# A change to a kernel

A Trainium2 kernel in raw Bass. Each change is traced through the code before it is run; then its result is given, and at the end why.

## The inputs

The reference program's inputs, by name, type and shape:

~~~text
x: float32 [128, 32, 128]
itok_B_0_15: int32 [128]
itok_B_0_8: int32 [128]
L0_cond_weights: float32 [16, 128, 128]
L0_cond_b: float32 [16, 128]
L0_ffn_w_router: float32 [16, 128]
L0_ffn_gate_up_proj: float32 [16, 128, 512]
L0_ffn_down_proj: float32 [16, 256, 128]
L0_ffn_w_gate: float32 [256, 128]
L0_ffn_w_up: float32 [256, 128]
L0_ffn_w_down: float32 [128, 256]
L1_cond_W1: float32 [10, 128, 32]
L1_cond_b1: float32 [10, 32]
L1_cond_W2: float32 [10, 32, 128]
L1_cond_b2: float32 [10, 128]
L1_cond_gamma: float32 [10, 128]
L1_cond_beta: float32 [10, 128]
L1_ffn_router_w: float32 [128, 8]
L1_ffn_w1: float32 [8, 128, 512]
L1_ffn_b1: float32 [8, 512]
L1_ffn_w2: float32 [8, 512, 128]
L1_ffn_b2: float32 [8, 128]
L1_ffn_sw1: float32 [128, 512]
L1_ffn_sb1: float32 [512]
L1_ffn_sw2: float32 [512, 128]
L1_ffn_sb2: float32 [128]
~~~

## The kernel

This version passes the check below. Parts that the changes do not touch are left out, as marked.

~~~python
import concourse.bass as bass
from concourse import mybir
from contextlib import ExitStack
def adaln_moe_two_layers(
    nc: bass.Bass,
    x: bass.AP,
    subj: bass.AP,
    lang: bass.AP,
    c0_w: bass.AP,
    c0_b: bass.AP,
    f0_router: bass.AP,
    f0_gate_up: bass.AP,
# ... lines 13 to 31 left out
    out: bass.AP,
):
# ... lines 34 to 39 stand in the diff
    ds = bass.ds
    P = 128
    T, H = x.shape
    B = subj.shape[1]
    S = T // B
    NSUB = c0_w.shape[0]
    E0, _, F0x2 = f0_gate_up.shape
    F0 = F0x2 // 2
    C0 = F0 // P
    NLANG = c1_b2.shape[0]
    A = c1_w1.shape[1] // NLANG
    E1, _, F1 = f1_w1.shape
    C1 = F1 // P
    TOP_K = 2
    CAP = min(max(4, -(-TOP_K * 5 * T // (4 * E1))), T)
# ... lines 55 to 58 left out
    NT = T // P
    G = 4
    NG = NT // G
    GB = G * P // S
    GP = G * P
    QB = P // S
    NBLK = NT + E0 - 1
    NBLKP = -(-NBLK // 4) * 4
    U = 2
    UP = U * P
    GPE = CAP // UP
    NQ = E1 * GPE
# ... lines 71 to 73 left out
    HID = NLANG * A
    NCH = -(-HID // P)
    TAIL = HID - (NCH - 1) * P
    LASTK = TAIL + NLANG
    KROWS = [P] * (NCH - 1) + [LASTK]
    assert CAP % UP == 0 and TAIL % 32 == 0 and NG % 2 == 0 and E1 % 2 == 0 and GPE % 2 == 1
    rows0 = nc.dram_tensor("rows0", (NBLKP * P, ROW), fp32).ap()
    back0 = nc.dram_tensor("back0", (T, H), fp32).ap()
    rows1 = nc.dram_tensor("rows1", (E1 * CAP, ROW), fp32).ap()
    back1 = nc.dram_tensor("back1", (TOP_K * T, H), fp32).ap()
    x_g = x.rearrange("(g i p) h -> g p i h", p=P, i=G)
    out_g = out.rearrange("(g i p) h -> g p i h", p=P, i=G)
    back0_g = back0.rearrange("(g i p) h -> g p i h", p=P, i=G)
# ... lines 87 to 90 left out
    with ctx:
        def sb(name, shape, dt=fp32):
            return ctx.enter_context(nc.sbuf_tensor(name, shape, dt))
        def sem(name):
            return ctx.enter_context(nc.semaphore(name))
        acc = sb("acc", [P, NT, H])
        featT = sb("featT", [P, T])
        disp = sb("disp", [P, NT, ROW])
        c0w = sb("c0w", [P, NSUB * H])
        w_gu = sb("w_gu", [P, E0 * F0x2])
        w_dn = sb("w_dn", [P, E0 * C0 * H])
        shg = sb("shg", [P, F0])
        shu = sb("shu", [P, F0])
        shd = sb("shd", [P, C0, H])
        rt0 = sb("rt0", [P, E0])
        rt1 = sb("rt1", [P, E1])
# ... lines 107 to 113 stand in the diff
        sw2 = sb("sw2", [P, C1, H])
# ... lines 115 to 125 stand in the diff
        GX = 4 * F1
        grp_x = [w_gu[:, GX + k * U * ROW:GX + (k + 1) * U * ROW].rearrange("p (u r) -> p u r", r=ROW)
                 for k in range(NX)]
# ... lines 129 to 134 stand in the diff
        blk_y = [sb(f"blk_y{s}", [P, H]) for s in range(4)]
        blk_i = [sb(f"blk_i{s}", [P, 1], i32) for s in range(4)]
# ... lines 137 to 143 left out
        ident = sb("ident", [P, P])
# ... lines 145 to 147 left out
        subjI = sb("subjI", [NSUB, B], i32)
        langI = sb("langI", [NLANG, B], i32)
# ... lines 150 to 157 stand in the diff
        c0bT = sb("c0bT", [P, B])
        gamT = sb("gamT", [P, B])
        betT = sb("betT", [P, B])
        RT = NT // 4
# ... lines 162 to 170 left out
        before = sb("before", [P, E1], bf16)
# ... lines 172 to 184 left out
        padF = sb("padF", [P, E0])
        endE = sb("endE", [P, E0])
        ones_f = sb("ones_f", [P, E0])
# ... lines 188 to 195 stand in the diff
        rstd = [sb(f"rstd{k}", [P, G]) for k in range(2)]
        nmr = [sb(f"nmr{k}", [P, G]) for k in range(2)]
        epsc = sb("epsc", [P, 1])
        PS = [ctx.enter_context(nc.psum_tensor(f"PS{i}", [P, 512], fp32)) for i in range(8)]
        x_ld = [sem(f"x_ld{g}") for g in range(NG)]
        ld_small = sem("ld_small")
        ld_c0w = sem("ld_c0w")
        ld_tab = sem("ld_tab")
# ... lines 204 to 206 left out
        ld_l1 = sem("ld_l1")
        zero0 = sem("zero0")
        zero1 = sem("zero1")
        poolk = sem("poolk")
        dch = sem("dch")
        dve_ready = sem("dve_ready")
        pe_tab = sem("pe_tab")
# ... lines 214 to 230 left out
        blocks0 = sem("blocks0")
# ... lines 232 to 249 left out
        e_ix = sem("e_ix")
        y0_ld = [sem(f"y0_ld{k}") for k in range(4)]
# ... lines 252 to 257 stand in the diff
        b_var = sem("b_var")
        b_std = sem("b_std")
# ... lines 260 to 278 left out
        s_dn = sem("s_dn")
        s_ac = sem("s_ac")
# ... lines 281 to 288 stand in the diff
        q_oc = sem("q_oc")
        q_ix = sem("q_ix")
# ... lines 291 to 296 left out
        mm = nc.tensor.matmul
        def at(ap, i):
            return ap[i] if isinstance(i, int) else ap[ds(i, 1)].squeeze(0)
        def tile(buf, i):
# ... lines 301 to 310 stand in the diff
            for g in range(1, NG):
                sp.dma_start(acc[:, g * G:(g + 1) * G, :], x_g[g]).then_inc(x_ld[g], 16)
# ... lines 313 to 319 stand in the diff
                             zrow[:, 0:zw]).then_inc(zero0, 16)
            sp.dma_start(w_gu[:, :].rearrange("p (e f) -> p e f", e=E0),
# ... lines 322 to 330 left out
            sp.wait_ge(dve_ready, 1)
            sp.dma_start(a_w1[:, 0:HID], c1_w1).then_inc(ld_l1, 16)
            for c in range(NCH - 1):
                sp.dma_start(a_w2[:, c, :], c1_w2[c * P:(c + 1) * P, :]).then_inc(ld_l1, 16)
                sp.dma_start(a_b1[:, c:c + 1], c1_b1[c * P:(c + 1) * P, :]).then_inc(ld_l1, 16)
            c = NCH - 1
            sp.dma_start(a_w2[0:TAIL, c, :], c1_w2[c * P:HID, :]).then_inc(ld_l1, 16)
            sp.dma_start(a_w2[TAIL:LASTK, c, :], c1_b2).then_inc(ld_l1, 16)
            sp.dma_start(a_b1[0:TAIL, c:c + 1], c1_b1[c * P:HID, :]).then_inc(ld_l1, 16)
            sp.dma_start(sw1[:, :], f1_sh_w1).then_inc(ld_l1, 16)
            sp.dma_start(sw2[:, :, :], f1_sh_w2.rearrange("(c p) h -> p c h", p=P)).then_inc(ld_l1, 16)
            sp.dma_start(sb1[:, :], f1_sh_b1).then_inc(ld_l1, 16)
            sp.dma_start(sb2[:, :], f1_sh_b2.partition_broadcast(P)).then_inc(ld_l1, 16)
            def load_block(j, s, first=False):
# ... lines 345 to 347 left out
                sp.dma_start(blk_x[s][:, :], at(rows0_b, j)).then_inc(bx_ld[s], 16)
# ... lines 349 to 351 left out
            with sp.Fori(0, NBLKP // 4 - 1) as it:
                for s in range(4):
                    load_block(it * 4 + (4 + s), s)
            for s in range(4):
                sp.wait_ge(by_st[s], 16 * (NBLKP // 4))
# ... lines 357 to 377 stand in the diff
            for m in range(NX):
                load_group(m, m, first=True)
# ... lines 380 to 389 stand in the diff
                sp.wait_ge(gy_st[k], 16 * U * (NQ // 2))
            for g in range(NG):
                for k in range(TOP_K):
                    sp.dma_start(back[k][g], back1_g[k, g]).then_inc(fy_ld[g], 16)
            for g in range(NG):
                sp.wait_ge(f_ac, g + 1)
                sp.dma_start(out_g[g], acc[:, g * G:(g + 1) * G, :]).then_inc(o_st, 16)
            sp.wait_ge(o_st, 16 * NG)
# ... lines 398 to 412 stand in the diff
            gp.memset(rst1[:, :].rearrange("p (e i) -> p e i", i=RT)[:, :, 0:1], 0.0).then_inc(poolk, 1)
            gp.iota(rowI[:, :], pattern=[[1, 1]], base=0, channel_multiplier=1).then_inc(poolk, 1)
            gp.iota(codes[:, :], pattern=[[-P, NT]], base=FAR, channel_multiplier=-1,
                    allow_small_or_imprecise_dtypes=True).then_inc(poolk, 1)
            gp.iota(revE[:, :], pattern=[[-1, E0]], base=E0, channel_multiplier=0,
                    allow_small_or_imprecise_dtypes=True).then_inc(poolk, 1)
            gp.iota(baseE[:, :], pattern=[[CAP, E1]], base=-DROP, channel_multiplier=0,
                    allow_small_or_imprecise_dtypes=True).then_inc(poolk, 1)
            gp.iota(jrow[:, :], pattern=[[P, NBLKP]], base=0, channel_multiplier=0,
# ... lines 422 to 428 stand in the diff
            pool.wait_ge(poolk, 19)
            gp.tensor_copy(disp[:, :, H:ROW], codes[:, :].unsqueeze(2)).then_inc(codes0, 1)
            pool.wait_ge(zero0, 16 * (NBLKP // 4))
# ... lines 432 to 440 left out
            with pool.Fori(0, NBLKP // 4) as it:
                for s in range(4):
                    pool.wait_ge(e_oc, it * 4 + (s + 1))
# ... lines 444 to 477 left out
        def _(eng):
            sc = nc.scalar
            def cp(dst, src):
                return sc.activation(dst, src, ACT.Copy)
# ... lines 482 to 505 left out
            for n in range(NG):
                for c in range(C0):
                    eng.wait_ge(pe_gu, 2 * C0 * n + 2 * c + 1)
                    if n >= 1:
                        eng.wait_ge(act_done, C0 * (n - 1) + c + 1)
# ... lines 511 to 515 left out
            def copy_xT(j, k):
                eng.wait_ge(e_xt, j + 1)
                cp(blk_xT[k][:, :], PS[5 + k][:, 0:P]).then_inc(e_xc, 1)
            def silu(j, k):
                eng.wait_ge(e_gu, j + 1)
                sc.activation(blk_s[k][:, :], PS[k][:, 0:F0], ACT.Silu).then_inc(e_sl, 1)
            def copy_aT(j, k):
                eng.wait_ge(e_ta, j + 1)
                cp(blk_aT[k][:, :], PS[2 + k][:, 0:F0]).then_inc(e_at, 1)
# ... lines 525 to 536 left out
            for j in range(NBLKP - 4, NBLKP):
                act_stage(j, j % 2, last=j == NBLKP - 1)
            copy_aT(NBLKP - 1, (NBLKP - 1) % 2)
# ... lines 540 to 546 stand in the diff
                   PS[6][:, :].rearrange("p (i h) -> p i h", h=H)).then_inc(b_tk, 1)
            def shared1_silu(n):
                for c in range(C1):
                    eng.wait_ge(s_gu, C1 * n + c + 1)
                    eng.wait_ge(b_w2, NG)
                    if n >= 2:
                        eng.wait_ge(s_dn, n - 1)
# ... lines 554 to 556 left out
            for n in range(NG + 2):
                if n + 1 < NG:
                    copy_x1(n + 1)
                if n < NG:
                    for c in range(NCH):
                        eng.wait_ge(b_w1, NCH * n + c + 1)
                        if n >= 2:
                            eng.wait_ge(b_w2, n - 1)
                        sc.activation(act[n % 2][0:KROWS[c], c, :], PS[1 + c][0:KROWS[c], :], ACT.Relu,
                                      bias=a_b1[0:KROWS[c], c:c + 1]).then_inc(b_rl, 1)
                if 1 <= n < NG + 1:
                    k = (n - 1) % 2
                    eng.wait_ge(b_var, n)
# ... lines 570 to 572 left out
                if 1 <= n < NG + 1:
                    eng.wait_ge(b_nb, n)
# ... lines 575 to 580 left out
            eng.wait_ge(ex_in, 1)
            sc.activation(t1[:, 0:NT * E1], t1[:, 0:NT * E1], ACT.Exp).then_inc(ex_out, 1)
            eng.preload_act_table(ACT.Silu)
            for n in range(1, NG):
# ... lines 585 to 608 stand in the diff
                    ins = sc.activation(back[1][g][:, i, :], back[1][g][:, i, :], ACT.Copy,
                                        scale=wk[:, 1, g * G + i:g * G + i + 1])
                ins.then_inc(f_sc, 1)
        @block.vector
        def _(dve):
            v = nc.vector
            chain = [0]
            def link(ins):
                chain[0] += 1
                ins.then_inc(dch, 1)
# ... lines 619 to 625 stand in the diff
            dve.wait_ge(poolk, 19)
            link(v.tensor_copy(rowF[:, :], rowI[:, :]))
            link(v.tensor_scalar(other[:, :], colL[:, :], rowF[0:NLANG, :], -BIG, ALU.not_equal, ALU.mult))
            dve.wait_ge(ld_tab, 16 * 7)
# ... lines 630 to 632 left out
            v.engine_nop().then_inc(dve_ready, 1)
            dve.wait_ge(pe_tab, 1)
# ... lines 635 to 650 left out
            for n in range(NG + 1):
                if n >= 1:
                    m = n - 1
                    dve.wait_ge(pe_ht, n)
                    v.tensor_tensor(featT[:, m * GP:n * GP].rearrange("p (b s) -> p b s", s=S),
                                    PS[5][:, :].rearrange("p (b s) -> p b s", s=S),
                                    bc(c0bT[:, m * GB:n * GB].unsqueeze(2), [P, GB, S]),
                                    ALU.add).then_inc(hT_done, 1)
# ... lines 659 to 663 left out
                if n >= 1:
                    dve.wait_ge(pe_l, n)
                    v.tensor_copy(lg[:, m * G * E0:n * G * E0], PS[6][:, 0:G * E0]).then_inc(lg_done, 1)
# ... lines 667 to 669 left out
            def glu0(n):
                for c in range(C0):
                    dve.wait_ge(sil_done, C0 * n + c + 1)
                    dve.wait_ge(pe_gu, 2 * C0 * n + 2 * c + 2)
                    if n >= 2:
                        dve.wait_ge(pe_dn, n - 1)
                    v.tensor_tensor(act[n % 2][:, c, :], PS[2 * c + 1][:, :], sil[:, c, :],
                                    ALU.mult).then_inc(act_done, 1)
            def add0(n):
                dve.wait_ge(pe_dn, n + 1)
                a = acc[:, n * G:(n + 1) * G, :]
                v.tensor_tensor(a, a, PS[4][:, :].rearrange("p (i h) -> p i h", h=H), ALU.add).then_inc(acc0, 1)
# ... lines 682 to 694 left out
            link(v.tensor_tensor(t3[:, :], t3[:, :], mask[:, :], ALU.mult))
            link(v.tensor_reduce(slotF[:, 0, :], by_t(t3[:, :], NT), AX.X, ALU.add))
            v.tensor_copy(slot[:, 0, :], slotF[:, 0, :]).then_inc(slots0, 1)
# ... lines 698 to 705 stand in the diff
                add0(n - 1)
            def index(j, s, turn, first=False):
                dve.wait_ge(bx_ld[s], turn * 16 + 16)
                if not first:
                    dve.wait_ge(by_st[s], turn * 16)
                v.tensor_scalar(blk_i[s][:, :], blk_x[s][:, H:ROW], -1.0, float(FAR), ALU.mult,
                                ALU.add).then_inc(e_ix, 1)
            def glu(j, k):
                dve.wait_ge(e_sl, j + 1)
                v.tensor_tensor(blk_a[k][:, :], PS[k][:, F0:F0x2], blk_s[k][:, :], ALU.mult).then_inc(e_ac, 1)
# ... lines 716 to 728 left out
            for j in range(NBLKP - 2, NBLKP):
                result(j, j % 4)
            dve.wait_ge(acc0, NG)
# ... lines 732 to 738 stand in the diff
                cols = slice(k * WE + i0 * E1, k * WE + (i0 + n) * E1)
                link(v.scalar_tensor_tensor(out=keep[:, cols], in0=pos, scalar=float(CAP), in1=mask[:, cols],
                                            op0=ALU.is_lt, op1=ALU.mult))
# ... lines 742 to 747 left out
                v.tensor_scalar(slot[:, k, i0:i0 + n], slotF[:, k, i0:i0 + n], float(DROP), None,
                                ALU.add).then_inc(slots1, 1)
            def first_choices(r):
                cols = slice(r * RT * E1, (r + 1) * RT * E1)
# ... lines 752 to 754 left out
            def first_slots(r):
# ... lines 756 to 758 left out
                    link(v.tensor_copy(before[:, :], last))
# ... lines 760 to 768 stand in the diff
                    first_slots((n - 3) * G // RT - 1)
                if 1 <= n < NG + 1:
# ... lines 771 to 773 left out
                    dve.wait_ge(x1_done, n)
# ... lines 775 to 784 left out
                if 2 <= n < NG + 2:
# ... lines 786 to 790 left out
                    v.tensor_tensor(f3, f3, bc(betT[:, g * GB:(g + 1) * GB].unsqueeze(2), [P, GB, S]),
                                    ALU.add).then_inc(b_xn, 1)
                if 1 <= n < NG + 1:
                    dve.wait_ge(b_std, n)
                    link(v.reciprocal(rstd[k][:, :], rstd[k][:, :]))
                    v.scalar_tensor_tensor(out=nmr[k][:, :], in0=mv[:, :, 0], scalar=-1.0, in1=rstd[k][:, :],
                                           op0=ALU.mult, op1=ALU.mult).then_inc(b_nb, 1)
# ... lines 798 to 811 left out
            v.tensor_tensor(te(t1[:, 0:WE], E1), te(lg[:, 0:WE], E1), bc(m1[:, :].unsqueeze(2), L3),
                            ALU.subtract).then_inc(ex_in, 1)
# ... lines 814 to 843 left out
            def q_index(k, turn):
# ... lines 845 to 870 stand in the diff
                    t = g * G + i
                    ins = v.scalar_tensor_tensor(out=acc[:, t, :], in0=back[0][g][:, i, :], scalar=wk[:, 0, t:t + 1],
                                                 in1=acc[:, t, :], op0=ALU.mult, op1=ALU.add)
                link(ins)
                dve.wait_ge(f_sc, g + 1)
                a = acc[:, g * G:(g + 1) * G, :]
                v.tensor_tensor(a, a, back[1][g], ALU.add).then_inc(f_ac, 1)
        @block.tensor
# ... lines 879 to 890 stand in the diff
                    pe.wait_ge(xT_done, n)
# ... lines 892 to 898 stand in the diff
                if n >= 1:
# ... lines 900 to 908 left out
                if n < NG:
# ... lines 910 to 912 left out
                    _, offs = nc.values_load_multi_w_load_instructions(
                        w0off[0:1, n * GB:(n + 1) * GB], engines=(mybir.EngineType.PE,), min_val=0,
                        max_val=(NSUB - 1) * H, skip_runtime_bounds_check_because="subjects are under NSUB")
# ... lines 916 to 957 left out
            mm(PS[5][:, :], ones_b[:, :], seen[:, :], start=False, stop=True).then_inc(pe_rank0, 1)
# ... lines 959 to 962 left out
            def x_tr(j, s, turn, k):
                pe.wait_ge(bx_ld[s], turn * 16 + 16)
                tr(PS[5 + k][:, 0:P], blk_x[s][:, 0:H]).then_inc(e_xt, 1)
            def gate_up(j, k, off):
                pe.wait_ge(e_xc, j + 1)
                mm(PS[k][:, :], blk_xT[k][:, :], w_gu[:, ds(off, F0x2)], start=True, stop=True).then_inc(e_gu, 1)
            def a_tr(j, k):
                pe.wait_ge(e_ac, j + 1)
                for c in range(C0):
                    last = tr(tile(PS[2 + k], c), tile(blk_a[k], c))
                last.then_inc(e_ta, 1)
            def down(j, k, off, first=False):
                pe.wait_ge(e_at, j + 1)
                if not first:
                    pe.wait_ge(e_oc, j - 1)
                for c in range(C0):
# ... lines 979 to 1029 stand in the diff
            WE = NT * E1
            def rank1(r):
                cols = slice(r * RT * E1, (r + 1) * RT * E1)
# ... lines 1033 to 1041 left out
            def shared1_up(n):
                for c in range(C1):
                    if n >= 1:
# ... lines 1045 to 1067 stand in the diff
                    rank1((n - 3) * G // RT - 1)
                if 1 <= n < NG + 1:
                    m = n - 1
                    pe.wait_ge(b_rl, NCH * n)
# ... lines 1072 to 1101 left out
            def shared1_down(n):
                pe.wait_ge(s_sl, C1 * (n + 1))
                if n >= 1:
                    pe.wait_ge(s_ac, n)
                for i in range(G):
                    for c in range(C1):
                        last = mm(tile(PS[4], i), tile(act[n % 2][:, c, :], i), sw2[:, c, :],
                                  start=c == 0, stop=c == C1 - 1)
                last.then_inc(s_dn, 1)
            shared1_down(0)
# ... lines 1112 to 1123 stand in the diff
            shared1_down(NG - 1)
            def q_tr(k, turn):
                pe.wait_ge(gx_ld[k], turn * 16 + 16)
                for u in range(U):
                    last = tr(tile(PS[0], u), grp_x[k][:, u, 0:H])
# ... lines 1129 to 1136 stand in the diff
                pe.wait_ge(q_sl, q * C1 + C1)
                if not first:
                    pe.wait_ge(q_oc, q - 1)
                for u in range(U):
                    for c in range(C1):
                        last = mm(PS[5 + k][:, u * P:(u + 1) * P], act[k][:, c, u * P:(u + 1) * P],
# ... lines 1143 to 1166 stand in the diff
def kernel(**inputs):
    import numpy as np
# ... lines 1169 to 1175 left out
    nl, _, na = lw1.shape
# ... lines 1177 to 1213 left out
~~~

## The check

Each version is built for the chip and then run in the instruction-level simulator with its race detector on. The run must end, and the outputs must be finite and agree with the reference within bounds. A version can fail by a data race, a semaphore race, a deadlock, NaN or inf, wrong values, a read of memory that it has not written, or a refusal by the build. The simulator fills memory that was never written with NaN and refuses most reads of bytes that still belong to an earlier tile.

## Change 1, to the kernel above

~~~diff
--- before.py
+++ after.py
@@ -34,6 +34,7 @@
     fp32 = mybir.dt.float32
     bf16 = mybir.dt.bfloat16
     i32 = mybir.dt.int32
+    fp32r = mybir.dt.float32r
     ALU = mybir.AluOpType
     ACT = mybir.ActivationFunctionType
     AX = mybir.AxisListType
@@ -107,7 +108,9 @@
         c0bs = sb("c0bs", [NSUB, H])
         gam = sb("gam", [NLANG, H])
         bet = sb("bet", [NLANG, H])
-        a_w1 = sb("a_w1", [P, (NCH - 1) * P + LASTK])
+        a_w1 = sb("a_w1", [P, NCH * P])
+        a_w1h = sb("a_w1h", [P, NCH * P], fp32r)
+        a_w1l = sb("a_w1l", [P, NCH * P], fp32r)
         a_w2 = sb("a_w2", [P, NCH, H])
         a_b1 = sb("a_b1", [P, NCH])
         sw1 = sb("sw1", [P, F1])
@@ -115,11 +118,13 @@
         sb1 = sb("sb1", [P, C1])
         sb2 = sb("sb2", [P, H])
         xT = [sb(f"xT{k}", [P, GP]) for k in range(2)]
+        xh = [sb(f"xh{k}", [P, GP], fp32r) for k in range(2)]
+        xl = [sb(f"xl{k}", [P, GP], fp32r) for k in range(2)]
         condS = sb("condS", [P, G, H])
         act = [sb(f"act{k}", [P, C1, GP]) for k in range(2)]
         sil = sb("sil", [P, C0, GP])
-        y0g = [sb(f"y0g{k}", [P, G, H]) for k in range(4)]
-        nrm = [sb(f"nrm{k}", [P, G, H]) for k in range(2)]
+        y0g = [w_dn[:, k * GP:(k + 1) * GP].rearrange("p (i h) -> p i h", h=H) for k in range(4)]
+        nrm = [c0w[:, k * GP:(k + 1) * GP].rearrange("p (i h) -> p i h", h=H) for k in range(2)]
         w1r = [w_gu[:, k * F1:(k + 1) * F1] for k in range(2)]
         w2r = [w_gu[:, (2 + k) * F1:(3 + k) * F1].rearrange("p (c h) -> p c h", c=C1) for k in range(2)]
         NX = GPE
@@ -129,6 +134,8 @@
         FX = GX + NX * U * ROW
         back = [[a[:, o + g * GP:o + (g + 1) * GP].rearrange("p (i h) -> p i h", h=H) for g in range(NG)]
                 for a, o in ((w_dn, 0), (w_gu, FX))]
+        w1h = [sb(f"w1h{k}", [P, F1], fp32r) for k in range(2)]
+        w1l = [sb(f"w1l{k}", [P, F1], fp32r) for k in range(2)]
         b1r = [sb(f"b1r{k}", [P, C1]) for k in range(2)]
         b2r = [sb(f"b2r{k}", [P, H]) for k in range(2)]
         blk_x = [sb(f"blk_x{s}", [P, ROW]) for s in range(4)]
@@ -150,8 +157,8 @@
         w0off = sb("w0off", [1, B], i32)
         rowI = sb("rowI", [P, 1], i32)
         rowF = sb("rowF", [P, 1])
-        colL = sb("colL", [NLANG, HID + NLANG])
-        other = sb("other", [NLANG, HID + NLANG], bf16)
+        colL = sb("colL", [NLANG, NCH * P])
+        other = sb("other", [NLANG, NCH * P], bf16)
         hot0 = sb("hot0", [NSUB, B])
         hot1 = sb("hot1", [NLANG, B])
         hot1b = sb("hot1b", [NLANG, B], bf16)
@@ -188,8 +195,7 @@
         jrow = sb("jrow", [1, NBLKP])
         cmpj = sb("cmpj", [1, NBLKP, E0 - 1])
         bexp = sb("bexp", [1, NBLKP])
-        guo = sb("guo", [1, NBLKP], i32)
-        dno = sb("dno", [1, NBLKP], i32)
+        w_at = sb("w_at", [1, NBLKP + 2, 2], i32)
         cnt1 = sb("cnt1", [P, E1])
         bn6 = sb("bn6", [P, G, 6])
         mv = sb("mv", [P, G, 2])
@@ -252,6 +258,8 @@
         x1_done = sem("x1_done")
         b_xt = sem("b_xt")
         b_xc = sem("b_xc")
+        b_xl = sem("b_xl")
+        b_ws = sem("b_ws")
         b_w1 = sem("b_w1")
         b_rl = sem("b_rl")
         b_w2 = sem("b_w2")
@@ -281,8 +289,11 @@
         gx_ld = [sem(f"gx_ld{k}") for k in range(NX)]
         gy_st = [sem(f"gy_st{k}") for k in range(2)]
         w_ld = [sem(f"w_ld{k}") for k in range(2)]
+        wb_ld = [sem(f"wb_ld{k}") for k in range(2)]
         q_xt = sem("q_xt")
         q_xc = sem("q_xc")
+        q_xl = sem("q_xl")
+        w_sp = sem("w_sp")
         q_gu = sem("q_gu")
         q_sl = sem("q_sl")
         q_dn = sem("q_dn")
@@ -301,10 +312,10 @@
             return buf[:, i * P:(i + 1) * P]
         @block.sync
         def _(sp):
+            sp.dma_start(acc[:, 0:G, :], x_g[0]).then_inc(x_ld[0], 16)
             sp.dma_start(w0off[:, :], subj).then_inc(ld_small, 16)
             sp.dma_start(subjI[:, :], subj.partition_broadcast(NSUB)).then_inc(ld_tab, 16)
             sp.dma_start(langI[:, :], lang.partition_broadcast(NLANG)).then_inc(ld_tab, 16)
-            sp.dma_start(acc[:, 0:G, :], x_g[0]).then_inc(x_ld[0], 16)
             for dst, src in ((c0bs[:, :], c0_b), (gam[:, :], c1_gamma), (bet[:, :], c1_beta),
                              (rt0[:, :], f0_router), (rt1[:, :], f1_router)):
                 sp.dma_start(dst, src).then_inc(ld_tab, 16)
@@ -313,7 +324,7 @@
             sp.dma_start(shg[:, :], f0_sh_gate).then_inc(ld_sh0, 16)
             sp.dma_start(shu[:, :], f0_sh_up).then_inc(ld_sh0, 16)
             sp.dma_start(shd[:, :, :], f0_sh_down.rearrange("(c p) h -> p c h", p=P)).then_inc(ld_sh0, 16)
-            sp.wait_ge(poolk, 1)
+            sp.wait_ge(poolk, 3)
             zw = ROW * 4
             for r in range(0, NBLKP * P, P * 4):
                 sp.dma_start(rows0[r:r + P * 4, :].rearrange("(p a) r -> p (a r)", p=P),
@@ -357,21 +368,25 @@
             for g in range(NG):
                 if g >= 4:
                     sp.wait_ge(x1_done, g - 3)
-                sp.dma_start(y0g[g % 4][:, :, :], back0_g[g]).then_inc(y0_ld[g % 4], 16)
-            def load_weights(e, k, free_at=None):
+                sp.dma_start(y0g[g % 4], back0_g[g]).then_inc(y0_ld[g % 4], 16)
+            def load_weights(e, k, split=None):
+                if split is not None:
+                    sp.wait_ge(w_sp, split)
+                sp.dma_start(w1r[k], at(f1_w1, e)).then_inc(w_ld[k], 16)
+            def load_rest(e, k, free_at=None):
                 if free_at is not None:
                     sp.wait_ge(q_oc, free_at)
-                sp.dma_start(w1r[k], at(f1_w1, e)).then_inc(w_ld[k], 16)
-                sp.dma_start(w2r[k], at(f1_w2, e).rearrange("(c p) h -> p c h", p=P)).then_inc(w_ld[k], 16)
-                sp.dma_start(b1r[k][:, :], at(f1_b1, e)).then_inc(w_ld[k], 16)
-                sp.dma_start(b2r[k][:, :], f1_b2[ds(e, 1), :].partition_broadcast(P)).then_inc(w_ld[k], 16)
+                sp.dma_start(w2r[k], at(f1_w2, e).rearrange("(c p) h -> p c h", p=P)).then_inc(wb_ld[k], 16)
+                sp.dma_start(b1r[k][:, :], at(f1_b1, e)).then_inc(wb_ld[k], 16)
+                sp.dma_start(b2r[k][:, :], f1_b2[ds(e, 1), :].partition_broadcast(P)).then_inc(wb_ld[k], 16)
             def load_group(m, k, first=False):
                 if not first:
                     sp.wait_ge(q_xt, m - (NX - 1))
                     sp.wait_ge(q_ix, m - (NX - 1))
                 sp.dma_start(grp_x[k], at(rows1_q, m)).then_inc(gx_ld[k], 16)
-            load_weights(0, 0)
-            load_weights(1, 1)
+            for e in range(2):
+                load_weights(e, e)
+                load_rest(e, e)
             for k in range(TOP_K):
                 for h in range(2):
                     sp.wait_ge(sc1[k][h], 16 * (NT // 2))
@@ -380,10 +395,13 @@
             with sp.Fori(0, E1 // 2 - 1) as it:
                 for u in range(2 * GPE):
                     load_group(it * (2 * GPE) + (NX + u), u % NX)
+                    if u == 0:
+                        load_weights(it * 2 + 2, 0, it * 2 + 1)
                     if u == GPE:
-                        load_weights(it * 2 + 2, 0, it * (2 * GPE) + GPE)
+                        load_rest(it * 2 + 2, 0, it * (2 * GPE) + GPE)
+                        load_weights(it * 2 + 3, 1, it * 2 + 2)
                     if u == 2 * GPE - 1:
-                        load_weights(it * 2 + 3, 1, it * (2 * GPE) + 2 * GPE)
+                        load_rest(it * 2 + 3, 1, it * (2 * GPE) + 2 * GPE)
             for m in range(NX + (E1 // 2 - 1) * 2 * GPE, NQ):
                 load_group(m, m % NX)
             for k in range(2):
@@ -398,15 +416,16 @@
         @block.gpsimd
         def _(pool):
             gp = nc.gpsimd
+            gp.memset(ident[:, :], 0.0).then_inc(poolk, 1)
+            pool.wait_ge(poolk, 1)
+            gp.affine_select(out=ident[:, :], in_=ident[:, :], compare_op=ALU.not_equal, fill=1.0,
+                             base=0, pattern=[[-1, P]], channel_multiplier=1).then_inc(poolk, 1)
             gp.memset(zrow[:, :], 0.0).then_inc(poolk, 1)
-            gp.memset(ident[:, :], 0.0).then_inc(poolk, 1)
             gp.memset(tri[:, :], -1.0).then_inc(poolk, 1)
             gp.memset(ones_b[:, :], 1.0).then_inc(poolk, 1)
             gp.memset(rst[:, :], 1.0).then_inc(poolk, 1)
             gp.memset(rst1[:, :], 1.0).then_inc(poolk, 1)
-            pool.wait_ge(poolk, 6)
-            gp.affine_select(out=ident[:, :], in_=ident[:, :], compare_op=ALU.not_equal, fill=1.0,
-                             base=0, pattern=[[-1, P]], channel_multiplier=1).then_inc(poolk, 1)
+            pool.wait_ge(poolk, 7)
             gp.affine_select(out=tri[:, :], in_=tri[:, :], compare_op=ALU.is_ge, fill=0.0,
                              base=0, pattern=[[-1, P]], channel_multiplier=1).then_inc(poolk, 1)
             gp.memset(rst[:, :].rearrange("p (e i) -> p e i", i=NT)[:, :, 0:1], 0.0).then_inc(poolk, 1)
@@ -422,7 +441,7 @@
                     allow_small_or_imprecise_dtypes=True).then_inc(poolk, 1)
             gp.iota(colL[:, 0:HID], pattern=[[1, NLANG], [0, A]], base=0, channel_multiplier=0,
                     allow_small_or_imprecise_dtypes=True).then_inc(poolk, 1)
-            gp.iota(colL[:, HID:HID + NLANG], pattern=[[1, NLANG]], base=0, channel_multiplier=0,
+            gp.iota(colL[:, HID:NCH * P], pattern=[[1, NCH * P - HID]], base=0, channel_multiplier=0,
                     allow_small_or_imprecise_dtypes=True).then_inc(poolk, 1)
             gp.memset(ones_f[:, :], 1.0).then_inc(poolk, 1)
             gp.memset(epsc[:, :], LN_EPS).then_inc(poolk, 1)
@@ -540,7 +559,7 @@
             eng.wait_ge(ld_l1, 16 * (2 * (NCH - 1) + 8))
             def copy_x1(n):
                 eng.wait_ge(b_xt, n + 1)
-                cp(xT[n % 2][:, :], PS[0][:, :]).then_inc(b_xc, 1)
+                cp(xh[n % 2][:, :], PS[0][:, :]).then_inc(b_xc, 1)
             def copy_rows(m):
                 eng.wait_ge(b_bt, m + 1)
                 cp(disp[:, m * G:(m + 1) * G, 0:H],
@@ -585,24 +604,27 @@
                 shared1_silu(n)
             def q_copy(q, q_slot):
                 eng.wait_ge(q_xt, q + 1)
-                cp(xT[q_slot][:, 0:UP], PS[0][:, 0:UP]).then_inc(q_xc, 1)
-            def q_silu(q, k, e):
+                cp(xh[q_slot][:, 0:UP], PS[0][:, 0:UP]).then_inc(q_xc, 1)
+            def q_silu(q, k, e, biases=None):
+                if biases is not None:
+                    eng.wait_ge(wb_ld[e], biases)
                 for c in range(C1):
                     if c % 2 == 0:
                         eng.wait_ge(q_gu, q * (C1 // 2) + (c // 2 + 1))
                     sc.activation(act[k][:, c, 0:UP], PS[1 + k * (C1 // 2) + c // 2][:, (c % 2) * UP:(c % 2 + 1) * UP],
                                   ACT.Silu, bias=b1r[e][:, c:c + 1]).then_inc(q_sl, 1)
-            def q_stage(q, k, e, last=False):
+            def q_stage(q, b, it48=0, last=False):
                 if not last:
-                    q_copy(q + 1, 1 - k)
-                q_silu(q, k, e)
+                    q_copy(q + 1, (b + 1) % 2)
+                q_silu(q, b % 2, b // GPE % 2,
+                       it48 + (b // (2 * GPE) + 1) * 48 if b % GPE == 0 else None)
             q_copy(0, 0)
-            q_stage(0, 0, 0)
+            q_stage(0, 0)
             with eng.Fori(0, E1 // 2 - 1) as it:
                 for u in range(2 * GPE):
-                    q_stage(it * (2 * GPE) + (1 + u), (1 + u) % 2, (1 + u) // GPE % 2)
+                    q_stage(it * (2 * GPE) + (1 + u), 1 + u, it * 48)
             for q in range(1 + (E1 // 2 - 1) * 2 * GPE, NQ):
-                q_stage(q, q % 2, q // GPE % 2, last=q == NQ - 1)
+                q_stage(q, q, last=q == NQ - 1)
             for g in range(NG):
                 eng.wait_ge(fy_ld[g], 16 * TOP_K)
                 for i in range(G):
@@ -619,7 +641,7 @@
                 dve.wait_ge(dch, chain[0])
             def bc(ap, shape):
                 return ap.to_broadcast(shape)
-            v.memset(a_w1[:, HID:(NCH - 1) * P + LASTK], 0.0)
+            v.memset(a_w1[:, HID:NCH * P], 0.0)
             v.memset(a_b1[TAIL:LASTK, NCH - 1:NCH], 1.0).then_inc(dve_ready, 1)
             dve.wait_ge(ld_small, 16)
             link(v.tensor_scalar(w0off[:, :], w0off[:, :], float(H), None, ALU.mult))
@@ -698,8 +720,8 @@
             link(v.tensor_tensor(cmpj[:, :, :], bc(jrow[:, :].unsqueeze(2), [1, NBLKP, E0 - 1]),
                                  bc(endE[0:1, 0:E0 - 1].unsqueeze(1), [1, NBLKP, E0 - 1]), ALU.is_ge))
             link(v.tensor_reduce(bexp[:, :], cmpj[:, :, :], AX.X, ALU.add))
-            v.tensor_scalar(guo[:, :], bexp[:, :], float(F0x2), None, ALU.mult)
-            v.tensor_scalar(dno[:, :], bexp[:, :], float(C0 * H), None, ALU.mult).then_inc(blocks0, 1)
+            v.tensor_scalar(w_at[:, 0:NBLKP, 0], bexp[:, :], float(F0x2), None, ALU.mult)
+            v.tensor_scalar(w_at[:, 2:NBLKP + 2, 1], bexp[:, :], float(C0 * H), None, ALU.mult).then_inc(blocks0, 1)
             for n in range(1, NG + 1):
                 if n < NG:
                     glu0(n)
@@ -732,7 +754,7 @@
             def residual(n):
                 dve.wait_ge(y0_ld[n % 4], 16 * (n // 4 + 1))
                 a = acc[:, n * G:(n + 1) * G, :]
-                v.tensor_tensor(a, a, y0g[n % 4][:, :, :], ALU.add).then_inc(x1_done, 1)
+                v.tensor_tensor(a, a, y0g[n % 4], ALU.add).then_inc(x1_done, 1)
             WE = NT * E1
             L3 = [P, NT, E1]
             def choice_slots(k, i0, n, pos):
@@ -760,9 +782,21 @@
                 else:
                     link(v.tensor_tensor(before[:, :], before[:, :], last, ALU.add))
                 choice_slots(0, r * RT, RT, PS[7][:, WE:WE + RT * E1])
+            def x1_low(n):
+                dve.wait_ge(b_xc, n + 1)
+                if n >= 2:
+                    dve.wait_ge(b_w1, NCH * (n - 1))
+                v.tensor_tensor(xl[n % 2][:, :], PS[0][:, :], xh[n % 2][:, :].bitcast(fp32),
+                                ALU.subtract).then_inc(b_xl, 1)
+            dve.wait_ge(ld_l1, 16 * (2 * (NCH - 1) + 8))
+            link(v.tensor_copy(a_w1h[:, :], a_w1[:, :]))
+            v.tensor_tensor(a_w1l[:, :], a_w1[:, :], a_w1h[:, :].bitcast(fp32), ALU.subtract).then_inc(b_ws, 1)
             residual(0)
+            x1_low(0)
             residual(1)
             for n in range(NG + 3):
+                if n + 1 < NG:
+                    x1_low(n + 1)
                 if n + 2 < NG:
                     residual(n + 2)
                 if (n - 3) * G % RT == 0 and n > 3:
@@ -845,26 +879,41 @@
                 dve.wait_ge(gx_ld[k], turn * 16 + 16)
                 v.tensor_scalar(grp_i[k][:, :], grp_x[k][:, :, H], -1.0, float(FAR), ALU.mult,
                                 ALU.add).then_inc(q_ix, 1)
+            def q_low(q, k):
+                dve.wait_ge(q_xc, q + 1)
+                v.tensor_tensor(xl[k][:, 0:UP], PS[0][:, 0:UP], xh[k][:, 0:UP].bitcast(fp32),
+                                ALU.subtract).then_inc(q_xl, 1)
+            def split_weights(k, loaded):
+                dve.wait_ge(w_ld[k], loaded)
+                link(v.tensor_copy(w1h[k][:, :], w1r[k]))
+                v.tensor_tensor(w1l[k][:, :], w1r[k], w1h[k][:, :].bitcast(fp32), ALU.subtract).then_inc(w_sp, 1)
             def q_result(q, k, e, turn=None):
                 dve.wait_ge(q_dn, q + 1)
                 if turn is not None:
                     dve.wait_ge(gy_st[k], turn * (16 * U))
                 v.tensor_tensor(grp_y[k][:, :, :], PS[5 + k][:, 0:UP].rearrange("p (u h) -> p u h", h=H),
                                 bc(b2r[e][:, :].unsqueeze(1), [P, U, H]), ALU.add).then_inc(q_oc, 1)
+            def q_stage(q, b, it1=0, it2=0, itg=0):
+                if not (isinstance(q, int) and q + 2 >= NQ):
+                    q_index((b + 2) % NX, it2 + (b + 2) // NX)
+                    q_low(q + 2, b % 2)
+                q_result(q, b % 2, b // GPE % 2, itg + b // 2 if b >= 2 else None)
+                if b % (2 * GPE) == 1:
+                    split_weights(1, 16 * (it1 + b // (2 * GPE) + 1))
+                if b % (2 * GPE) == GPE + 1 and not (isinstance(q, int) and q + GPE >= NQ):
+                    split_weights(0, 16 * (it1 + b // (2 * GPE) + 2))
+            split_weights(0, 16)
             q_index(0, 0)
             q_index(1, 0)
+            q_low(0, 0)
+            q_low(1, 1)
             for q in range(2):
-                q_index(q + 2, 0)
-                q_result(q, q, 0)
+                q_stage(q, q)
             with dve.Fori(0, E1 // 2 - 1) as it:
                 for u in range(2 * GPE):
-                    b = 2 + u
-                    q_index((b + 2) % NX, it * 2 + (b + 2) // NX)
-                    q_result(it * (2 * GPE) + b, b % 2, b // GPE % 2, it * GPE + b // 2)
+                    q_stage(it * (2 * GPE) + (2 + u), 2 + u, it, it * 2, it * GPE)
             for q in range(2 + (E1 // 2 - 1) * 2 * GPE, NQ):
-                if q + 2 < NQ:
-                    q_index((q + 2) % NX, (q + 2) // NX)
-                q_result(q, q % 2, q // GPE % 2, q // 2)
+                q_stage(q, q)
             for g in range(NG):
                 dve.wait_ge(fy_ld[g], 16 * TOP_K)
                 for i in range(G):
@@ -879,12 +928,6 @@
         def _(pe):
             def tr(dst, src, k=P):
                 return nc.tensor.transpose(dst, src, ident[0:k, 0:k])
-            pe.wait_ge(dve_ready, 2)
-            pe.wait_ge(ld_tab, 16 * 7)
-            pe.wait_ge(poolk, 19)
-            mm(PS[6][:, 0:B], c0bs[:, :], hot0[:, :], start=True, stop=True)
-            mm(PS[6][:, B:2 * B], gam[:, :], hot1[:, :], start=True, stop=True)
-            mm(PS[6][:, 2 * B:3 * B], bet[:, :], hot1[:, :], start=True, stop=True).then_inc(pe_tab, 1)
             def x_in(n):
                 pe.wait_ge(x_ld[n], 16)
                 if n >= 1:
@@ -892,7 +935,14 @@
                 for i in range(G):
                     last = tr(tile(PS[0], i), acc[:, n * G + i, :])
                 last.then_inc(pe_xt, 1)
+            pe.wait_ge(poolk, 2)
             x_in(0)
+            pe.wait_ge(dve_ready, 2)
+            pe.wait_ge(ld_tab, 16 * 7)
+            pe.wait_ge(poolk, 19)
+            mm(PS[6][:, 0:B], c0bs[:, :], hot0[:, :], start=True, stop=True)
+            mm(PS[6][:, B:2 * B], gam[:, :], hot1[:, :], start=True, stop=True)
+            mm(PS[6][:, 2 * B:3 * B], bet[:, :], hot1[:, :], start=True, stop=True).then_inc(pe_tab, 1)
             for n in range(NG + 1):
                 if n + 1 < NG:
                     x_in(n + 1)
@@ -979,51 +1029,46 @@
                     last = mm(PS[4 if k == 0 else 7][:, 0:H], blk_aT[k][:, c * P:(c + 1) * P],
                               w_dn[:, ds(off + c * H, H)], start=c == 0, stop=c == C0 - 1)
                 last.then_inc(e_dn, 1)
-            def offsets(tab, at, n, most):
+            def offsets(j, n):
                 _, vals = nc.values_load_multi_w_load_instructions(
-                    tab[0:1, ds(at, n)], engines=(mybir.EngineType.PE,), min_val=0, max_val=most,
+                    w_at[0:1, ds(j, n), :].rearrange("o j k -> o (j k)"), engines=(mybir.EngineType.PE,), min_val=0,
+                    max_val=(E0 - 1) * max(F0x2, C0 * H),
                     skip_runtime_bounds_check_because="a count of at most E0 - 1, times the stride")
-                return vals
-            GU_MAX = (E0 - 1) * F0x2
-            DN_MAX = (E0 - 1) * C0 * H
+                return vals[0::2], [nc.s_assert_within(
+                    v, 0, (E0 - 1) * C0 * H, skip_runtime_bounds_check_because="the down weights' stride")
+                    for v in vals[1::2]]
             pe.wait_ge(acc0, NG)
             pe.wait_ge(blocks0, 1)
             pe.wait_ge(slots0, 1)
             pe.wait_ge(tok_done, NG)
             pe.wait_ge(ld_gu, 16)
             pe.wait_ge(ld_dn, 16)
-            def pe_stages(j0, turn, s_off, stages, offs_g, offs_d, lo=None):
-                for i in range(stages):
-                    s = i % 4
+            def pe_stages(j0, turn, offs_g, offs_d):
+                for i in range(len(offs_g)):
                     j = j0 + i
                     static = isinstance(j, int)
                     if not (static and j == NBLKP - 1):
-                        x_tr(j + 1, (s + 1) % 4, turn + (1 if s == 3 else 0), (s + 1) % 2)
-                    gate_up(j, s % 2, offs_g[i])
+                        x_tr(j + 1, (i + 1) % 4, turn + (i + 1) // 4, (i + 1) % 2)
+                    gate_up(j, i % 2, offs_g[i])
                     if not (static and j < 2):
-                        down(j - 2, s % 2, offs_d[i], first=static and j < 4)
+                        down(j - 2, i % 2, offs_d[i], first=static and j < 4)
                     if not (static and j < 1):
-                        a_tr(j - 1, (s + 1) % 2)
+                        a_tr(j - 1, (i + 1) % 2)
             x_tr(0, 0, 0, 0)
-            og = offsets(guo, 0, 4, GU_MAX)
-            od = offsets(dno, 0, 2, DN_MAX)
-            pe_stages(0, 0, 0, 4, og, [None, None] + list(od))
-            with pe.Fori(0, NBLKP // 4 - 2) as it:
-                og = offsets(guo, it * 4 + 4, 4, GU_MAX)
-                od = offsets(dno, it * 4 + 2, 4, DN_MAX)
-                pe_stages(it * 4 + 4, it + 1, 0, 4, og, od)
-            og = offsets(guo, NBLKP - 4, 4, GU_MAX)
-            od = offsets(dno, NBLKP - 6, 6, DN_MAX)
-            pe_stages(NBLKP - 4, NBLKP // 4 - 1, 0, 4, og, od)
-            down(NBLKP - 2, 0, od[4])
+            pe_stages(0, 0, *offsets(0, 4))
+            with pe.Fori(0, (NBLKP - 8) // 8) as it:
+                pe_stages(it * 8 + 4, it * 2 + 1, *offsets(it * 8 + 4, 8))
+            pe_stages(NBLKP - 4, NBLKP // 4 - 1, *offsets(NBLKP - 4, 4))
+            _, od = offsets(NBLKP, 2)
+            down(NBLKP - 2, 0, od[0])
             a_tr(NBLKP - 1, 1)
-            down(NBLKP - 1, 1, od[5])
+            down(NBLKP - 1, 1, od[1])
             pe.wait_ge(e_oc, NBLKP)
             pe.wait_ge(ld_l1, 16 * (2 * (NCH - 1) + 8))
             def x1_in(n):
                 pe.wait_ge(x1_done, n + 1)
                 if n >= 1:
-                    pe.wait_ge(b_xc, n)
+                    pe.wait_ge(b_xl, n)
                 for i in range(G):
                     last = tr(tile(PS[0], i), acc[:, n * G + i, :])
                 last.then_inc(b_xt, 1)
@@ -1045,23 +1090,26 @@
                         pe.wait_ge(s_sl, C1 * (n - 1) + c + 1)
                     mm(PS[c][:, :], sw1[:, c * P:(c + 1) * P], featT[:, n * GP:(n + 1) * GP],
                        start=True, stop=True).then_inc(s_gu, 1)
+            pe.wait_ge(b_ws, 1)
             x1_in(0)
             for n in range(NG + 3):
                 if n == NG + 1:
-                    pe.wait_ge(b_xc, NG)
+                    pe.wait_ge(b_xl, NG)
                     pe.wait_ge(b_rl, NCH * NG)
                     pe.wait_ge(b_var, NG)
                     shared1_up(0)
                 if n + 1 < NG:
                     x1_in(n + 1)
                 if n < NG:
-                    pe.wait_ge(b_xc, n + 1)
+                    pe.wait_ge(b_xl, n + 1)
                     if n >= 1:
                         pe.wait_ge(b_rl, NCH * n)
                     for c in range(NCH):
-                        cols = slice(c * P, c * P + KROWS[c])
-                        mm(PS[1 + c][0:KROWS[c], :], a_w1[:, cols], xT[n % 2][:, :], start=True, stop=False)
-                        mm(PS[1 + c][0:KROWS[c], :].rearrange("p (b s) -> p b s", s=S), other[:, cols],
+                        cols = slice(c * P, (c + 1) * P)
+                        mm(PS[1 + c][:, :], a_w1h[:, cols], xh[n % 2][:, :], start=True, stop=False)
+                        mm(PS[1 + c][:, :], a_w1h[:, cols], xl[n % 2][:, :], start=False, stop=False)
+                        mm(PS[1 + c][:, :], a_w1l[:, cols], xh[n % 2][:, :], start=False, stop=False)
+                        mm(PS[1 + c][:, :].rearrange("p (b s) -> p b s", s=S), other[:, cols],
                            hot1b[:, n * GB:(n + 1) * GB].unsqueeze(2).to_broadcast([NLANG, GB, S]),
                            start=False, stop=True).then_inc(b_w1, 1)
                 if (n - 3) * G % RT == 0 and n > 3:
@@ -1112,12 +1160,12 @@
             rank1(NT // RT - 1)
             shared1_up(1)
             shared1_up(2)
-            shared1_down(1)
             pe.wait_ge(b_tk, NG)
             pe.wait_ge(mk1, NT // RT + 1)
             mm(PS[6][:, 0:E1], ones_b[:, :], before[:, :], start=True, stop=True)
             mm(PS[5][:, 0:WE], tri[:, :], mask[:, WE:2 * WE], start=True, stop=False)
             mm(PS[5][:, 0:WE], ones_b[:, :], seen[:, WE:2 * WE], start=False, stop=True).then_inc(pe_rank1, 1)
+            shared1_down(1)
             for n in range(3, NG):
                 shared1_up(n)
                 shared1_down(n - 1)
@@ -1129,8 +1177,11 @@
                 last.then_inc(q_xt, 1)
             def q_up(q, k, e):
                 for c in range(C1):
-                    last = mm(PS[1 + k * (C1 // 2) + c // 2][:, (c % 2) * UP:(c % 2 + 1) * UP],
-                              w1r[e][:, c * P:(c + 1) * P], xT[k][:, 0:UP], start=True, stop=True)
+                    y = PS[1 + k * (C1 // 2) + c // 2][:, (c % 2) * UP:(c % 2 + 1) * UP]
+                    high, low = (w[e][:, c * P:(c + 1) * P] for w in (w1h, w1l))
+                    mm(y, high, xh[k][:, 0:UP], start=True, stop=False)
+                    mm(y, high, xl[k][:, 0:UP], start=False, stop=False)
+                    last = mm(y, low, xh[k][:, 0:UP], start=False, stop=True)
                     if c % 2 == 1:
                         last.then_inc(q_gu, 1)
             def q_down(q, k, e, first=False):
@@ -1143,24 +1194,24 @@
                                   w2r[e][:, c, :], start=c == 0, stop=c == C1 - 1)
                 last.then_inc(q_dn, 1)
             def q_stage(q, w, e, we, k, turn, weights=None, first=False, last=False):
-                pe.wait_ge(q_xc, q + 1)
+                pe.wait_ge(q_xl, q + 1)
                 if not last:
                     q_tr(k, turn)
                 if weights is not None:
-                    pe.wait_ge(w_ld[e], weights)
+                    pe.wait_ge(w_sp, weights)
                 q_up(q, w, e)
                 if not (isinstance(q, int) and q == 0):
                     q_down(q - 1, 1 - w, we, first=first)
-            def q_args(b, it2=0, it64=0):
+            def q_args(b, it2=0):
                 return (b % 2, b // GPE % 2, (b - 1) // GPE % 2, (b + 1) % NX, it2 + (b + 1) // NX,
-                        (it64 + (b // (2 * GPE) + 1) * 64) if b % GPE == 0 else None)
+                        it2 + (b // GPE + 1) if b % GPE == 0 else None)
             pe.wait_ge(s_ac, NG)
             q_tr(0, 0)
             for q in range(3):
                 q_stage(q, *q_args(q), first=True)
             with pe.Fori(0, E1 // 2 - 1) as it:
                 for u in range(2 * GPE):
-                    q_stage(it * (2 * GPE) + (3 + u), *q_args(3 + u, it * 2, it * 64))
+                    q_stage(it * (2 * GPE) + (3 + u), *q_args(3 + u, it * 2))
             for q in range(3 + (E1 // 2 - 1) * 2 * GPE, NQ):
                 q_stage(q, *q_args(q), last=q == NQ - 1)
             q_down(NQ - 1, (NQ - 1) % 2, (E1 - 1) % 2)
~~~

### Trace

**Step 1. The diff in order.**
- `fp32r` is added.
- `a_w1` widens to NCH*P; `a_w1h/l`, `xh/xl`, `w1h/l` are new fp32r buffers.
- `y0g` becomes views of `w_dn`; `nrm` becomes views of `c0w`.
- `colL`, `other` widen to NCH*P; `guo`/`dno` become `w_at` [1, NBLKP+2, 2].
- New semaphores: `b_xl`, `b_ws`, `wb_ld`, `q_xl`, `w_sp`.
- sync: x group 0 moves first, `poolk` wait 1→3, `load_weights` is split in two, with a new order in the Fori.
- gpsimd: `ident` is built first; the colL iota is longer.
- scalar: copies go to `xh`; the wait on `wb_ld` moves here.
- vector: `w_at` writes, `x1_low`, weight splits, `q_low`, `q_stage` inside Fori.
- tensor: `x_in(0)` moves ahead of the tables, 8-block loop, three-term matmuls on PS[1+c], `shared1_down(1)` moves after the rank matmuls, waits on `b_xl`, `q_xl`, `w_sp`.

**Step 2. Pool counts.** ident memset = 1, affine_select = 2, zrow = 3, then tri, ones_b, rst, rst1 = 7. The sync wait of 3 covers zrow, since only one increment chain reaches it, although Pool cores do not act as a barrier to one another. The total stays 19. `x_in(0)` waits `poolk` 2, which covers the finished identity.

**Step 3. Aliases.** Are `w_dn` reads over before `y0g` lands? The sync queue first passes `wait_ge(by_st[s], 16 * (NBLKP // 4))`, and those stores follow the results of every `down`. `back[0]` reuses the columns only after the `gy_st` waits, which follow all residual adds through PE. `nrm` over `c0w`: layer-0 readers precede `pe_ht`, which DVE waited on. Closed for the printed readers.

**Step 4. Space.** 12 KiB is freed. xh/xl take 8 KiB, w1h/l with F1=512 take 8, and a_w1h/l at most 4. Growth is about 8 KiB; the full total cannot be formed from the printed lines.

**Step 5. Adapter stage.** `a_w1h` reads columns 0:HID (loaded, `ld_l1`) and HID:NCH*P (memset). `other` is covered by the longer iota. Extra output rows hold values that ACT does not read (`0:KROWS[c]`). Handshake n=0: residual(0) → x1_in(0) → b_xt 1 → b_xc 1 → x1_low(0) → b_xl 1 → x1_in(1). At trip n, `x1_low(n+1)` needs PE's trip n `x1_in(n+1)`, whose `x1_done` n+2 was given before. PS[0] is rewritten only after `b_xl`. No cycle is visible.

**Step 6. 8-block loop.** The loop needs NBLKP a multiple of 8. `w_gu` must hold 2048 + GPE*258 + T columns in E0*512, with NT a multiple of 8. For NT=32 and E0=16, NBLK=47 and NBLKP=48: 4 + 5*8 + 4 = 48. For NT=16 and E0=16 it is 32: 4+24+4. Turn numbers `it*2+1+(i+1)//4` match block (it*8+5+i)//4. Plausible shapes close this.

**Step 7. `w_at`.** Gate offsets fill rows 0..NBLKP-1 of column 0, and down offsets fill rows 2..NBLKP+1 of column 1. `offsets(0,4)` also loads (0,1) and (1,1), and `offsets(NBLKP,2)` loads (NBLKP,0) and (NBLKP+1,0). Nothing writes those four words under this new name. Their values are never used: `down` is skipped for j<2, and only `od` is taken at the end. The memory is filled with NaN, but these are int32 loads to registers that no address uses. Whether the simulator refuses such a load is not stated, so a G risk stays open.

**Step 8. Rank order.** `shared1_down(1)` after pe_rank1 drops the `s_ac` wait before writing PS[5] and PS[6]. `b_tk` NG and `mk1` guard them. DVE lines between ex_in and q_index are left out; nothing is assumed of them.

**Step 9. Expert loop counts, GPE=5 and E1=8 as an instance.** w_sp: initial 1, b=1→2, b=6→3, b=11→4. PE wants 1 at q=0, 2 at b=5, 3 at b=10 and 4 at b=5 with it=1. Sync reloads w1r[0] after w_sp 1 and w1r[1] after w_sp 2. wb_ld: ACT wants 48 at b=0 and b=5, and 96 at b=10 and at the next b=5; each load adds 48. PE reads w2r after q_sl, which follows ACT's wait. The last splits, q=31 with w_ld[1]≥64 and b=6 of it=2 with w_ld[0]≥64, match four loads each. q=36 is skipped by `q + GPE >= NQ`. Counts close.

**Step 10. Overwriting w1h and xl.** At stage 6, `q_low(8)` waited q_xc 9, so PE is past q_up(6); expert 0's w1h is free. xl[k] for q+2 follows q_tr(q+2), after q_up(q). Closed.

**Step 11. `link` inside `split_weights`.** The helper is `chain[0] += 1`, `ins.then_inc(dch, 1)`, `dve.wait_ge(dch, chain[0])`. `chain[0]` is a Python count fixed when the body is traced. Does it hold inside `dve.Fori(0, E1 // 2 - 1)`? The body contains b=2..11 and so two links. Let dch be C before the loop. They are coded as waits for C+1 and C+2.
- Trip 0: copy → C+1, wait C+1 is real; copy → C+2, wait C+2 is real.
- Trip 1: dch is already C+2. The copy to `w1h[0]` is issued, and the wait for C+1 passes at once. `tensor_tensor(w1l[0], w1r[0], w1h[0].bitcast(fp32))` reads `w1h[0]` with no completed-write ordering.

The Trainium skill's VectorE page states that the DRAIN does not make a same-engine read-after-write safe, and that without a semaphore the tail of the tile just written can be read stale. No instruction lies between the two. Earlier Fori bodies (`q_index`, `q_result`, `index`, `glu`) use no link, so this is the first stale count.

**Step 12. Does a second trip exist?** It needs E1≥6. CAP=2.5T/E1 must be an odd multiple of 256, with 1.25*NT*E1 ≤ 512 columns for PS[7]. T=4096 gives E1=8 and GPE=5, three trips. T=2048 with E1=4 would give one trip. The `n//4` turns and `g >= 4` branches suit NG=8, so three trips are likelier.

**Step 13. After the loop.** dch is then ahead by 2*(trips-1)=4. In the final loop, `link(ins)` before `v.tensor_tensor(a, a, back[1][g], ...)` also waits for a value already passed, leaving the read of `acc` unordered after its write. This is a second instance.

**Step 14. Weighing.** The stale `dch` wait is certain once a second trip runs, and shows as a read of `w1h` unordered with its write on the Vector queue. The unwritten `w_at` words come earlier in time, but their values are dead and a refusal is uncertain. The forecast is a data race on `w1h`, with the one-trip shape as the main way to escape.

Verdict before the run: it fails with a data race (chance of passing: 22 in 100).

### Result

The version read memory that it had not written, or went out of bounds.

~~~text
RuntimeError: Attempt to read data for sbuf tensor w_at (id: 118) accessed memory that's partially uninitialized
~~~

## Trying a fix

Step 7 found it: `w_at` in the message has four unwritten words, column 1 of rows 0 and 1, column 0 of rows `NBLKP` and `NBLKP + 1`, read by `offsets`. They need values before `blocks0`. The stale `dch` count of steps 11 and 13 is mended too.

~~~diff
--- before.py
+++ after.py
@@ -295,4 +295,5 @@
         q_xl = sem("q_xl")
         w_sp = sem("w_sp")
+        w_hi = sem("w_hi")
         q_gu = sem("q_gu")
         q_sl = sem("q_sl")
@@ -721,4 +722,6 @@
                                  bc(endE[0:1, 0:E0 - 1].unsqueeze(1), [1, NBLKP, E0 - 1]), ALU.is_ge))
             link(v.tensor_reduce(bexp[:, :], cmpj[:, :, :], AX.X, ALU.add))
+            v.tensor_scalar(w_at[:, 0:2, 1], bexp[:, 0:2], 0.0, None, ALU.mult)
+            v.tensor_scalar(w_at[:, NBLKP:NBLKP + 2, 0], bexp[:, 0:2], 0.0, None, ALU.mult)
             v.tensor_scalar(w_at[:, 0:NBLKP, 0], bexp[:, :], float(F0x2), None, ALU.mult)
             v.tensor_scalar(w_at[:, 2:NBLKP + 2, 1], bexp[:, :], float(C0 * H), None, ALU.mult).then_inc(blocks0, 1)
@@ -884,7 +887,8 @@
                 v.tensor_tensor(xl[k][:, 0:UP], PS[0][:, 0:UP], xh[k][:, 0:UP].bitcast(fp32),
                                 ALU.subtract).then_inc(q_xl, 1)
-            def split_weights(k, loaded):
-                dve.wait_ge(w_ld[k], loaded)
-                link(v.tensor_copy(w1h[k][:, :], w1r[k]))
+            def split_weights(k, turn):
+                dve.wait_ge(w_ld[k], turn * 16 + 16)
+                v.tensor_copy(w1h[k][:, :], w1r[k]).then_inc(w_hi, 1)
+                dve.wait_ge(w_hi, turn * 2 + (k + 1))
                 v.tensor_tensor(w1l[k][:, :], w1r[k], w1h[k][:, :].bitcast(fp32), ALU.subtract).then_inc(w_sp, 1)
             def q_result(q, k, e, turn=None):
@@ -900,8 +904,8 @@
                 q_result(q, b % 2, b // GPE % 2, itg + b // 2 if b >= 2 else None)
                 if b % (2 * GPE) == 1:
-                    split_weights(1, 16 * (it1 + b // (2 * GPE) + 1))
+                    split_weights(1, it1 + b // (2 * GPE))
                 if b % (2 * GPE) == GPE + 1 and not (isinstance(q, int) and q + GPE >= NQ):
-                    split_weights(0, 16 * (it1 + b // (2 * GPE) + 2))
-            split_weights(0, 16)
+                    split_weights(0, it1 + (b // (2 * GPE) + 1))
+            split_weights(0, 0)
             q_index(0, 0)
             q_index(1, 0)
~~~

All `w_at` words are now written before `blocks0`, and the four added words are zero, inside the asserted range. Splits alternate between slots 0 and 1, so `turn * 2 + (k + 1)` counts them exactly, the `w_ld` counts stay the same, and `dch` no longer moves inside a loop. The new risks are one more semaphore and a fault hidden later in the run, such as an ordering that rests on left-out lines or the precision of the three-term matmuls. A pass is likelier than not. Chance of passing: 77 in 100.

The patched version passed the check.

The run confirms that the patched version passes the check, with the padding of `w_at` written; it was not run on a chip. Filling the padding cures the reported read and changes no used value, so this half of the patch serves the check alone and alters nothing that the kernel computes. The `w_hi` hunks give each split a count that rises with every trip, but no run tested them alone, so no run shows that they were needed. The patch gives up no part of the change, at the price of one semaphore and two short vector instructions.

## Why change 1 failed

The deciding rule comes from the check: a load may not touch unwritten bytes, even when its value is dropped. Before the change `offsets` read `dno` from entry 0 and `[None, None]` was put in front, so no load left the written words. By the code, a chip is not harmed by this read: `down` is skipped for j < 2, the last gate offsets are discarded, and the bounds checks are marked as skipped at run time.

The trace in hindsight. Step 7 found the exact four words, then left the case open: "Whether the simulator refuses such a load is not stated". The check names a read of unwritten memory as a failure and does not exempt integers or unused values. Step 14 repeated this by calling a refusal "uncertain". `offsets(0, 4)` runs once, unconditionally, before the block loop and long before the expert loop, so its failure came ahead of the forecast race.

The second fault of steps 11 and 13 is separate, and no run showed it. `chain[0]` is fixed while the loop is traced, so from a second trip on the `dch` waits are already met. The Trainium skill's VectorE page says that DRAIN does not protect a same-engine read after a write, so a chip would be exposed if a second trip runs. In the patched version `split_weights` no longer calls `link`: the copy increments `w_hi` and the wait is for `turn * 2 + (k + 1)`. The expert loop then holds no link, so it no longer puts the later `dch` counts out of step. The numbers in steps 9, 12 and 13 recount correctly.

To carry over. When two tables are interleaved into one with a shift, list the words that each load covers against the words written, padding included. Under this check a load of an unwritten word fails even if its value is never used.
